# A change to a kernel

A Trainium2 kernel in raw Bass. Each change is traced through the code before it is run; then its result is given, and at the end why.

## The inputs

The reference program's inputs, by name, type and shape:

~~~text
L0_attn_x: float32 [8, 512, 128]
L0_attn_norm_w: float32 [128]
L0_attn_in_proj_w: float32 [772, 128]
L0_attn_conv_w: float32 [256, 1, 4]
L0_attn_conv_b: float32 [256]
L0_attn_A_log: float32 [4]
L0_attn_D: float32 [4]
L0_attn_dt_bias: float32 [4]
L0_attn_out_proj_w: float32 [128, 256]
L0_ffn_Wg: float32 [8, 128]
L0_ffn_W1: float32 [8, 512, 128]
L0_ffn_b1: float32 [8, 512]
L0_ffn_Wo: float32 [128, 256]
L0_ffn_bo: float32 [128]
L1_attn_ln_w: float32 [128]
L1_attn_ln_b: float32 [128]
L1_attn_Wh: float32 [128, 512]
L1_attn_bh: float32 [512]
L1_attn_Wqk: float32 [128, 128]
L1_attn_bqk: float32 [128]
L1_attn_qk_w: float32 [4, 128]
L1_attn_qk_b: float32 [4, 128]
L1_attn_rel_table: float32 [32]
L1_attn_Wout: float32 [256, 128]
L1_attn_bout: float32 [128]
L1_ffn_w_gate: int32 [384, 128]
L1_ffn_w_up: int32 [384, 128]
L1_ffn_w_down: int32 [128, 384]
~~~

## The kernel

This version passes the check below. Parts that the changes do not touch are left out, as marked.

~~~python
import concourse.bass as bass
from concourse import mybir
from contextlib import ExitStack
ALU = mybir.AluOpType
ACT = mybir.ActivationFunctionType
AX = mybir.AxisListType
F32 = mybir.dt.float32
F32R = mybir.dt.float32r
BF16 = mybir.dt.bfloat16
I32 = mybir.dt.int32
U32 = mybir.dt.uint32
P = 128
SEQS, TOK = 8, 512
CH = TOK // P
NT = SEQS * CH
HEADS, HD = 4, 64
INNER = HEADS * HD
EXPERTS, HID = 8, 256
GROUP = 32
FFN = 384
LN_EPS, RMS_EPS, TOP_EPS = 1e-5, 1e-6, 1e-9
FAR = -1e30
GATE_AT = (0, 1, 5, 11, 12, 14, 15, 16, 17, 19, 22, 23)
GATE_STEPS = 25
def t5_buckets():
# ... lines 26 to 33 stand in the diff
            return ctx.enter_context(nc.sbuf_tensor(name, shape, dt))
        def sem(name):
            return ctx.enter_context(nc.semaphore(name))
# ... lines 37 to 40 left out
        ps = ctx.enter_context(nc.psum_tensor("ps", [P, 8, 512], F32))
        def bank(b):
            return ps[:, b, :]
        ident = sb("ident", [P, P])
        identb = sb("identb", [P, P], BF16)
        negavg = sb("negavg", [P, P])
        avgrow = sb("avgrow", [1, P])
        cumneg = sb("cumneg", [P, P])
        allneg = sb("allneg", [P, P])
        far4 = sb("far4", [P, HEADS, P], BF16)
        mhalf = sb("mhalf", [P, 2, CH])
        iota8 = sb("iota8", [P, EXPERTS])
        iota8i = sb("iota8i", [P, EXPERTS], I32)
        near = sb("near", [P, P])
        before = sb("before", [P, P])
# ... lines 56 to 96 stand in the diff
        add = sb("add", [P, CH, P])
        stats_t = sb("stats_t", [P, CH, 6])
        mv = sb("mv", [P, CH, 2])
# ... lines 100 to 110 left out
        scratch = nc.dram_tensor("rel_scratch", [GROUP * 65], F32, kind="Internal").ap()
        early = ExitStack()
        def sb(name, shape, dt=F32):
            return early.enter_context(nc.sbuf_tensor(name, shape, dt))
# ... lines 115 to 118 left out
        NC = NT * HEADS
# ... lines 120 to 126 left out
        b1r = work[0:1]
# ... lines 128 to 137 left out
        sm = tails
# ... lines 139 to 141 left out
        cparts = wdtx[:, 0:3 * NC // 2].bitcast(BF16).rearrange("p (q n) -> p q n", q=3)
# ... lines 143 to 146 left out
        def sb(name, shape, dt=F32):
            return ctx.enter_context(nc.sbuf_tensor(name, shape, dt))
# ... lines 149 to 173 left out
        x_loaded, w1_loaded, weights_loaded, rel_written, rel_loaded = (
            sem(n) for n in ("x_loaded", "w1_loaded", "weights_loaded", "rel_written", "rel_loaded"))
        consts, zeroed, fillers = sem("consts"), sem("zeroed"), sem("fillers")
        set_v, set_t, set_a, set_g = sem("set_v"), sem("set_t"), sem("set_a"), sem("set_g")
        rows_moved, out_stored = sem("rows_moved"), sem("out_stored")
        zT_stashed = [sem(f"zT_stashed{k}") for k in range(2)]
# ... lines 180 to 185 left out
        fold_made, folded, w1hi_made, w1lo_made, dt_made = (
            sem(n) for n in ("fold_made", "folded", "w1hi_made", "w1lo_made", "dt_made"))
        step_v, step_a = sem("step_v"), sem("step_a")
        expA_made, cum_in_psum, cum_copied, parts_made, partsT_in_psum, shifted_made, wlo_made, resD_made = (
            sem(n) for n in ("expA_made", "cum_in_psum", "cum_copied", "parts_made", "partsT_in_psum", "shifted_made",
                             "wlo_made", "resD_made"))
# ... lines 192 to 195 left out
        G_made, T_made, D_made, E_made, M_made, dtx_made, btok_made, wdtx_made = (
            sem("A_" + n) for n in ("G", "T", "D", "E", "M", "dtx", "btok", "wdtx"))
# ... lines 198 to 205 left out
            sem("C_" + n) for n in ("kv", "kvs", "o", "og", "out", "cz", "czb"))
        gu_made, sg_made, hf_made, dn_made = (
            sem("D_" + n) for n in ("gu", "sg", "hf", "dn"))
# ... lines 209 to 215 stand in the diff
            engine.wait_ge(semaphore, value).then_inc(waited, 1)
        @block.sync
        def _(sp):
            def x_pair(j):
                sp.dma_start(X[:].rearrange("p (j two) c d -> p j (two c) d", two=2)[:, j],
                             x_pairs[j].rearrange("(c p) d -> p c d", p=P)).then_inc(x_loaded, 16)
            def w1_pair(j):
                sp.dma_start(w1.rearrange("p (j two) n -> p j two n", two=2)[:, j], w1_pairs[j].rearrange("e p n -> p e n")).then_inc(w1_loaded, 16)
            def stash(i, par):
                sp.wait_ge(hi_made, i + 1)
                sp.dma_start(XT_hi[:, i, :].bitcast(F32), ZT_hi[par][:].bitcast(F32)).then_inc(zT_stashed[par], 16)
                wait_apart(sp, lo_made, i + 1)
# ... lines 228 to 247 stand in the diff
                for q in range(3):
                    sp.dma_start(parts[3 * head + q:3 * head + q + 1, :, :], cpartsT[head:P:HEADS, q, :])\
                      .then_inc(rows_moved, 16)
            sp.wait_ge(shifted_made, 2 + len(set(BUCKETS[16:])))
            sp.dma_start(scratch.rearrange("(p n) -> p n", n=65), shifted[:]).then_inc(rel_written, 16)
            sp.wait_ge(rel_written, 16)
            sp.wait_ge(fillers, 1)
            for g in range(P // GROUP):
                sp.dma_start(near[GROUP * g:GROUP * (g + 1), GROUP * g:GROUP * (g + 1)],
                             scratch[0:GROUP * 64].rearrange("(p n) -> p n", n=64)[:, 0:GROUP])\
                  .then_inc(rel_loaded, 16)
            with sp.Fori(0, SEQS) as i:
                sp.wait_ge(x_final, i + 1)
                sp.dma_start(out[i].rearrange("(c p) d -> p c d", p=P), X[:, i]).then_inc(out_stored, 16)
            sp.wait_ge(out_stored, 16 * SEQS)
        NROWS = 16 * 3 * HEADS
        STEPS, STEPS_RES = (4, 4, 5, 3), 3
        @block.gpsimd
        def _(pool):
            pool.memset(ident[:], 0.0).then_inc(set_g, 1)
            pool.memset(negavg[:], -1.0 / P).then_inc(set_g, 1)
            pool.memset(avgrow[:], 1.0 / P).then_inc(set_g, 1)
            pool.memset(mhalf[:], -0.5).then_inc(set_g, 1)
            pool.memset(allneg[:], -1.0).then_inc(set_g, 1)
# ... lines 272 to 276 left out
            pool.iota(iota8i[:], pattern=[[1, EXPERTS]], base=0, channel_multiplier=0).then_inc(consts, 1)
            pool.wait_ge(consts, 3)
            pool.tensor_copy(iota8[:], iota8i[:]).then_inc(consts, 1)
            pool.tensor_copy(identb[:], ident[:]).then_inc(consts, 1)
            def scales(stage, i, done):
# ... lines 282 to 290 left out
                pool.tensor_scalar(vars_t[:, 0], v, LN_EPS, None, ALU.add).then_inc(pool_step, 1)
# ... lines 292 to 302 left out
                else:
# ... lines 304 to 306 left out
                    pool.tensor_scalar(shift[:], prod[:], 1.0, None, ALU.add).then_inc(scale_made, 1)
# ... lines 308 to 311 left out
            def res_scales(stage, i, done):
# ... lines 313 to 316 left out
                pool.tensor_scalar(rvar[:], rmv[:, :, 1], LN_EPS, None, ALU.add).then_inc(pool_step, 1)
# ... lines 318 to 323 left out
            pool.wait_ge(set_a, 1)
            pool.tensor_tensor(w_in_lo[:], w_in[:], w_in_hi[:].bitcast(F32), ALU.subtract).then_inc(wlo_made, 1)
            with pool.Fori(1, SEQS) as i:
# ... lines 327 to 332 left out
            pool.affine_select(out=headrows[:], in_=headrows[:], compare_op=ALU.is_ge, fill=0.0, base=0,
                               pattern=[[-3, HEADS], [0, P]], channel_multiplier=1).then_inc(set_g, 1)
            pool.affine_select(out=far4[:], in_=far4[:], compare_op=ALU.is_ge, fill=FAR, base=0,
                               pattern=[[0, HEADS], [1, P]], channel_multiplier=-1).then_inc(set_g, 1)
            pool.wait_ge(set_g, 10)
            pool.affine_select(out=headrows[:], in_=headrows[:], compare_op=ALU.is_ge, fill=0.0, base=2,
                               pattern=[[3, HEADS], [0, P]], channel_multiplier=-1).then_inc(set_g, 1)
# ... lines 340 to 343 left out
            pool.memset(before[:], 1.0 / GROUP).then_inc(fillers, 1)
            pool.wait_ge(fillers, 2)
# ... lines 346 to 352 stand in the diff
            pool.affine_select(out=near[:], in_=near[:], compare_op=ALU.is_ge, fill=FAR, base=0,
                               pattern=[[1, P]], channel_multiplier=-1).then_inc(fillers, 1)
            def decayedA(i, c):
                pool.wait_ge(dtx_made, i * CH + c + 1)
                pool.wait_ge(S_made, i * 3 + c)
                pool.tensor_tensor(wdtx[:].rearrange("p (h d) -> p h d", h=HEADS),
                                   dtx[:, c % 2].rearrange("p (h d) -> p h d", h=HEADS),
                                   etail_t[:, i, c, :].unsqueeze(2).to_broadcast([P, HEADS, HD]), ALU.mult)\
                    .then_inc(wdtx_made, 1)
            def stepA(i, c, par, done, first=False, last=False):
                if c + 1 < CH - 1:
                    decayedA(i, c + 1)
                    pool.wait_ge(st_made, i * 3 + c + 1)
                    pool.tensor_tensor(Sd[:].rearrange("p (h d) -> p h d", h=HEADS),
                                       St[:].rearrange("p (h d) -> p h d", h=HEADS),
                                       dec_t[:, i, c + 1, :].unsqueeze(2).to_broadcast([P, HEADS, HD]), ALU.mult)\
# ... lines 369 to 394 left out
            def stageB(i, done, nxt, first=False):
                for c in range(CH):
                    t = i * CH + c
                    pool.wait_ge(g_made, t * EXPERTS + 4 + BCREDIT)
                    b = gb[:, c % 2]
                    pool.tensor_tensor(b[:, 0:2], b[:, 0:2], b[:, 2:4], ALU.add).then_inc(half_made, 1)
                    if c == 0:
                        done = scales(*nxt, done)
                    pool.wait_ge(g_made, t * EXPERTS + 8 + BCREDIT)
                    pool.tensor_tensor(b[:, 4:6], b[:, 4:6], b[:, 6:8], ALU.add).then_inc(half_made, 1)
                    pool.wait_ge(half_made, t * 3 + 2)
                    pool.tensor_tensor(b[:, 0:2], b[:, 0:2], b[:, 4:6], ALU.add).then_inc(half_made, 1)
# ... lines 407 to 434 left out
            def lastD(i):
                pool.wait_ge(ladd_made, (i + 1) * CH)
                pool.tensor_tensor(X[:, i], X[:, i], last_add[:], ALU.add).then_inc(x_final, 1)
# ... lines 438 to 457 left out
        def _(act):
            def hi(stage, i, par, free, value):
# ... lines 460 to 462 left out
                act.activation(ZT_hi[par][:], bank(5), ACT.Copy).then_inc(hi_made, 1)
# ... lines 464 to 472 left out
            def residual(stage, i, tiles=range(CH)):
# ... lines 474 to 477 left out
                for c in tiles:
                    act.activation(add[:, c], RES[:, i, c], ACT.Identity, bias=res_shift[:, i, c:c + 1],
                                   scale=res_rstd[:, i, c:c + 1]).then_inc(add_made, 1)
# ... lines 481 to 510 stand in the diff
            def stage0(i, par, first=False, last=False):
                if not first:
                    act.wait_ge(dt_made, i - 1)
                hi(0, i, par, None if first else zT_stashed[par], (i - par) * 16)
                if not last:
                    z(0, i + 1)
                w1_part(i)
            z(0, 0)
            for par in range(2):
                stage0(par, par, first=True)
            with act.Fori(2, SEQS - 3, 2) as i:
                stage0(i, 0)
                stage0(i + 1, 1)
            stage0(SEQS - 2, 0)
            stage0(SEQS - 1, 1, last=True)
            act.wait_ge(step_v, 1)
            act.activation(sm[:, 1], sm[:, 0], ACT.Abs).then_inc(step_a, 1)
            act.wait_ge(step_a, 1)
            act.activation(sm[:, 2], sm[:, 1], ACT.Exp, scale=-1.0).then_inc(step_a, 1)
            def small(a):
                return a[:].rearrange("p s c h -> p (s c h)")
            act.wait_ge(cum_copied, 2)
# ... lines 533 to 541 stand in the diff
                act.activation(u[:, half], bank(half), ACT.Identity, bias=convb[:, half:half + 1],
                               scale=convw[:, half, 3:4]).then_inc(tap_made, 1)
# ... lines 544 to 548 left out
            def bcA(i, n):
# ... lines 550 to 555 left out
                act.activation((Bf, Cf)[n][:], bank(n), ACT.Copy).then_inc(bc_made, 1)
# ... lines 557 to 561 left out
            def decayA(i, c):
# ... lines 563 to 565 left out
                if c < CH - 1:
                    act.wait_ge(dtx_made, i * CH + c + 1)
                    act.wait_ge(S_made, i * 3 + c)
                    act.activation(Btok[:], bank(3)[:, INNER:INNER + P], ACT.Copy).then_inc(btok_made, 1)
            def stepA(i, c, par, first=False, last=False):
# ... lines 571 to 585 left out
                if last:
# ... lines 587 to 590 left out
                    if c == 3:
                        hi(1, 0, 0, zT_stashed[0], 16 * SEQS)
                if not first:
                    wait_apart(act, resA_made, (i - 1) * CH + c + 1)
                input_z(i, c, z1_made)
# ... lines 596 to 601 stand in the diff
                tanhA(0, half, 0, None)
            bcA(0, 0)
            tzA(0, 0, 0, None)
# ... lines 605 to 610 stand in the diff
                stageA(i + 1, 0)
            stageA(SEQS - 1, 1, last=True)
# ... lines 613 to 616 left out
            def accT_copy(t):
                act.wait_ge(accT_in_psum, t + 1)
                act.wait_ge(moe_made, t)
                act.activation(accT[:], bank(6)[:, 0:HID].rearrange("p (k n) -> p k n", k=2), ACT.Copy)\
                    .then_inc(accT_made, 1)
            def stageB(i, par, nxt, after, first=False, last=False):
                for c in range(CH):
                    t = i * CH + c
                    for e in range(EXPERTS):
                        n = t * EXPERTS + e
                        act.wait_ge(h_made, n + 1)
                        act.wait_ge(g_made, n + 1)
                        act.activation(sig[:, e % 4], bank(e % 4)[:, HID:2 * HID], ACT.Sigmoid).then_inc(sig_made, 1)
# ... lines 630 to 665 left out
            def kvC(i, c):
                act.wait_ge(kv_made, i * 3 + c + 1)
                act.wait_ge(o_made, i * 2)
                act.activation(kvs[:, c], bank(3)[:, 0:HID], ACT.Copy, scale=1.0 / GROUP).then_inc(kvs_made, 1)
            def stageC(i, par, nxt, last=False):
# ... lines 671 to 673 left out
                act.activation(lkt[:].rearrange("p c d -> p (c d)"), bank(2), ACT.Copy).then_inc(lkt_made, 1)
# ... lines 675 to 705 left out
            def residD(i):
                wait_apart(act, dn_made, i + 1)
                act.activation(RES[:, i].rearrange("p c d -> p (c d)"), bank(7), ACT.Copy).then_inc(resD_made, 1)
# ... lines 709 to 735 left out
        def _(dve):
            def apart(semaphore, value):
                wait_apart(dve, semaphore, value)
            def stats(stage, i):
                bn_stats(stage, i)
                bn_aggr(stage, i)
# ... lines 742 to 754 left out
            def x_add(stage, i):
                n = (stage - 1) * SEQS + i
                dve.wait_ge(add_made, (n + 1) * CH)
                dve.tensor_tensor(X[:, i], X[:, i], add[:], ALU.add).then_inc(x_new, 1)
            def lo(stage, i, par):
# ... lines 760 to 782 left out
            dve.memset(credit[:, 1:2], 0.0).then_inc(hf_made, DCREDIT)
            dve.wait_ge(x_loaded, 16)
# ... lines 785 to 799 stand in the diff
                dve.wait_ge(fold_made, i + 1)
                dve.tensor_tensor(w1[:, i, :], w1[:, i, :], bank(par), ALU.add).then_inc(folded, 1)
            stage0(0, 0, first=True)
            stage0(1, 1)
# ... lines 804 to 810 stand in the diff
            th3 = lambda a: a.rearrange("p (t h) -> p t h", h=HEADS)
            flat = lambda a: a[:].rearrange("p s c h -> p (s c h)")
            steps = [0]
            def step(ins):
                steps[0] += 1
                ins.then_inc(step_v, 1)
                dve.wait_ge(step_v, steps[0])
            dve.wait_ge(dt_made, SEQS)
            step(dve.tensor_tensor(th3(sm[:, 0]), th3(bank(2)[:, 0:NC]), cb(dtb[:]), ALU.add))
            dve.wait_ge(step_a, 2)
            step(dve.tensor_scalar(sm[:, 5], sm[:, 2], 2.0, None, ALU.add))
            step(dve.reciprocal(sm[:, 6], sm[:, 5]))
            step(dve.tensor_tensor(sm[:, 7], sm[:, 2], sm[:, 6], ALU.mult))
            step(dve.tensor_tensor(sm[:, 5], sm[:, 7], sm[:, 7], ALU.mult))
            step(dve.tensor_scalar(sm[:, 6], sm[:, 5], 1.0 / 15, None, ALU.mult))
            for k in (13, 11, 9, 7, 5, 3):
                step(dve.scalar_tensor_tensor(sm[:, 6], sm[:, 6], 1.0 / k, sm[:, 5], ALU.add, ALU.mult))
            step(dve.scalar_tensor_tensor(sm[:, 6], sm[:, 6], 1.0, sm[:, 7], ALU.add, ALU.mult))
            step(dve.tensor_scalar(sm[:, 1], sm[:, 0], 0.0, None, ALU.max))
            step(dve.scalar_tensor_tensor(flat(dt_t), sm[:, 6], 2.0, sm[:, 1], ALU.mult, ALU.add))
            dve.wait_ge(expA_made, 1)
            step(dve.tensor_tensor(th3(sm[:, 7]), th3(flat(dt_t)), cb(expA[:]), ALU.mult))
            assert steps[0] == 16
            dve.wait_ge(cum_in_psum, 2)
            dve.tensor_copy(sm[:, 3], bank(3)[:, 0:NC]).then_inc(cum_copied, 1)
            dve.wait_ge(cum_copied, 1)
            dve.tensor_tensor(sm[:, 4], bank(4)[:, 0:NC], sm[:, 3], ALU.subtract).then_inc(cum_copied, 1)
            dve.tensor_copy(cparts[:, 0], sm[:, 3]).then_inc(parts_made, 1)
            dve.wait_ge(parts_made, 1)
            dve.tensor_tensor(sm[:, 5], sm[:, 3], cparts[:, 0], ALU.subtract).then_inc(parts_made, 1)
            dve.wait_ge(parts_made, 2)
            dve.tensor_copy(cparts[:, 1], sm[:, 5]).then_inc(parts_made, 1)
            dve.wait_ge(parts_made, 3)
            dve.tensor_tensor(sm[:, 6], sm[:, 5], cparts[:, 1], ALU.subtract).then_inc(parts_made, 1)
            dve.wait_ge(parts_made, 4)
            dve.tensor_copy(cparts[:, 2], sm[:, 6]).then_inc(parts_made, 1)
# ... lines 847 to 873 stand in the diff
                return a[:, i, c, :].unsqueeze(2).to_broadcast([P, HEADS, HD])
            def convA(i, half):
                dve.wait_ge(tap_made, i * 2 + half + 1)
                for k in range(1, 4):
                    if k > 1:
                        dve.wait_ge(conv_made, i * 6 + 3 * half + k - 1)
                    dve.scalar_tensor_tensor(u[:, half, k:], bank(half)[:, 0:TOK - k], convw[:, half, 3 - k:4 - k],
                                             u[:, half, k:], ALU.mult, ALU.add).then_inc(conv_made, 1)
            def xcA(i, par):
                for half in range(2):
                    dve.wait_ge(th_made, i * 2 + half + 1)
                    dve.scalar_tensor_tensor(xc[par][:, half], xc[par][:, half], 1.0, u[:, half], ALU.add, ALU.mult)\
                       .then_inc(xc_made, 1)
            def gzA(i, par, half):
                dve.wait_ge(tz_made, i * 2 + half + 1)
                dve.scalar_tensor_tensor(gz[par][:, half], gz[par][:, half], 1.0, bank(1 - half), ALU.add, ALU.mult)\
# ... lines 890 to 903 left out
            def residA(t, i, c):
                dve.wait_ge(out_made, t + 1)
                dve.wait_ge(z1_made, t + 1)
                dve.tensor_tensor(RES[:, i, c], z1[:, c], bank(7)[:, 0:P], ALU.add).then_inc(resA_made, 1)
            def yfA(t, c, par, ring):
# ... lines 909 to 911 left out
                for half in range(2):
                    dve.scalar_tensor_tensor(yf[:, c % 2, half], xc[par][:, half, cols(c)], dskip[:, half:half + 1],
                                             bank(2)[:, cols(half)], ALU.mult, ALU.add).then_inc(yf_made, 1)
            def stepA(i, c, par, first=False, last=False):
# ... lines 916 to 924 left out
                if c == 0:
                    dve.tensor_copy(ytok[:, c % 2], bank(6)[:, 0:INNER]).then_inc(y_made, 1)
# ... lines 927 to 929 left out
                if c == 0:
                    dve.wait_ge(S_made, i * 3 + 1)
                    dve.tensor_copy(St[:], bank(7)[:, 0:INNER]).then_inc(st_made, 1)
                elif c < CH - 1:
                    dve.wait_ge(S_made, i * 3 + c + 1)
                    dve.wait_ge(sd_made, i * 2 + c)
                    dve.tensor_tensor(St[:], Sd[:], bank(7)[:, 0:INNER], ALU.add).then_inc(st_made, 1)
                if c > 0:
                    dve.wait_ge(y1_made, i * 3 + c)
                    dve.tensor_tensor(ytok[:, c % 2], ytok[:, c % 2], bank(6)[:, 0:INNER], ALU.add).then_inc(y_made, 1)
# ... lines 940 to 952 left out
                if last:
# ... lines 954 to 958 left out
                    if c == 3:
                        lo(1, 0, 0)
                if c == 1 and not first:
                    rbn_stats(1, i - 1)
                if c == 2 and not first:
                    rbn_aggr(1, i - 1)
# ... lines 965 to 975 stand in the diff
            with dve.Fori(1, SEQS - 2, 2) as i:
                stageA(i, 1)
# ... lines 978 to 983 left out
            def gateB(i, par, part):
                g = [i * GATE_STEPS + GATE_AT[part]]
# ... lines 986 to 990 left out
                def bc(a):
                    return a.to_broadcast([P, CH, EXPERTS])
                below, sg1, sg2, ex = (ge[:, k] for k in range(4))
                total, both, first, sum2 = (gs[:, k] for k in range(4))
                e2 = ex[:, :, EXPERTS]
# ... lines 996 to 1042 left out
            def accB(t, k, free):
# ... lines 1044 to 1046 left out
                dve.tensor_tensor(acc[k][:], gb[:, k, 0], gb[:, k, 1], ALU.add).then_inc(acc_made, 1)
# ... lines 1048 to 1055 left out
            def stageB(i, par, first=False, last=False):
                for c in range(CH):
                    t = i * CH + c
                    for e in range(EXPERTS):
                        dve.wait_ge(sig_made, t * EXPERTS + e + 1)
# ... lines 1061 to 1109 left out
            def stageC(i, par, nxt, first=False, last=False):
# ... lines 1111 to 1117 left out
                dve.tensor_tensor(lin, bank(7).rearrange("p (c i) -> p c i", c=CH),
                                  before[:].unsqueeze(1).to_broadcast([P, CH, P]), ALU.mult).then_inc(att_made, 1)
# ... lines 1120 to 1123 left out
                dve.tensor_tensor(at[:, 0], at[:, 0], at[:, 1], ALU.add).then_inc(att_made, 1)
# ... lines 1125 to 1175 left out
        def _(pe):
# ... lines 1177 to 1190 left out
            def zt(par, c=None):
                part = slice(0, TOK) if c is None else cols(c)
                return ZT_hi[par][:, part], ZT_lo[par][:, part]
            pe.wait_ge(consts, 5)
            def stage0(i, par):
                zT(0, i, None, None)
                pe.wait_ge(w1_loaded, (i + 2) * 8 if par == 0 else (i + 1) * 8)
                pe.wait_ge(early_loaded, 16 * NEARLY)
                pe.wait_ge(folded, max(i - 1, 0) if isinstance(i, int) else i - 1)
                pe.matmul(bank(par), negavg[:], w1[:, i, :], start=True, stop=False)
                pe.matmul(bank(par), avgrow[:], b1r[:, i, :], start=False, stop=True).then_inc(fold_made, 1)
                pe.wait_ge(lo_made, i + 1)
                pe.wait_ge(wlo_made, 1)
                for c in range(CH):
                    ins = split3(bank(2)[:, 0:NC].rearrange("p (s c h) -> p s c h", s=SEQS, c=CH)[:, i, c, :], zt(par, c),
                                 (w_in_hi[:, 768:772], w_in_lo[:, 768:772]))
                ins.then_inc(dt_made, 1)
            for par in range(2):
                stage0(par, par)
# ... lines 1210 to 1232 stand in the diff
                        (bc_made, i * 2 + 1), (gz_made, i * 2 + 1)][k]
                if not (k < 2 and isinstance(i, int) and i == 0):
                    pe.wait_ge(*used)
                col = PROJ[k]
                split3(bank(k % 2), (w_in_hi[:, col:col + P], w_in_lo[:, col:col + P]),
                       (XT_hi[:, i, :], XT_lo[:, i, :])).then_inc(proj_made, 1)
            def chunk_in(i, c, par):
# ... lines 1240 to 1247 left out
                if c < CH - 1:
                    ins = pe.transpose(bank(3)[:, INNER:INNER + P], Bf[:, cols(c)], ident[:])
                ins.then_inc(T_made, 1)
                pe.wait_ge(E_made, t)
                pe.matmul(bank(4), identb[:], far4[:].rearrange("p h i -> p (h i)"), start=True, stop=False)
# ... lines 1253 to 1274 left out
            def stepA(i, c, par, first=False, last=False):
# ... lines 1276 to 1289 left out
                if c < CH - 1:
# ... lines 1291 to 1294 left out
                    pe.matmul(bank(7)[:, 0:INNER], Btok[:], wdtx[:], start=True, stop=True).then_inc(S_made, 1)
                if not last:
                    for k in ((0,), (1,), (2, 3, 4), (5,))[c]:
                        projA(i + 1, k)
# ... lines 1299 to 1308 left out
                if c == CH - 1 and last:
                    zT(1, 0, M_made, NT)
# ... lines 1311 to 1326 stand in the diff
                stageA(i + 1, 0)
            stageA(SEQS - 1, 1, last=True)
# ... lines 1329 to 1333 left out
            def logitsB(i, par):
                pe.wait_ge(lo_made, SEQS + i + 1)
                pe.wait_ge(gate_v, i * GATE_STEPS)
                for c in range(CH):
                    ins = split3(bank(4)[:, c * EXPERTS:(c + 1) * EXPERTS], zt(par, c), (wg_hi[:], wg_lo[:]))
# ... lines 1339 to 1345 left out
            def moe_out(t, i, c):
# ... lines 1347 to 1349 left out
                for h in range(2):
                    ins = pe.matmul(bank(7)[:, cols(c)], accT[:, h], w_o[:, h], start=h == 0, stop=h == 1)
                ins.then_inc(moe_made, 1)
            def stageB(i, par, first=False, last=False):
                for c in range(CH):
                    t = i * CH + c
                    for e in range(EXPERTS):
                        pe.wait_ge(g_made, t * EXPERTS + e + 1)
# ... lines 1358 to 1363 left out
                        if e == 5 and c == 1:
                            zT(*((2, 0) if last else (1, i + 1)), None, None)
# ... lines 1366 to 1372 stand in the diff
                stageB(i, 1)
                stageB(i + 1, 0)
# ... lines 1375 to 1378 left out
            def w4p(a, b):
                return w4_hi[:, a:b], w4_lo[:, a:b]
            def projC(i, par, n):
# ... lines 1382 to 1385 left out
                elif n in (1, 4):
# ... lines 1387 to 1390 left out
                    for c in range(2):
                        ins = split3(bank(3 + k)[:, c * HID:(c + 1) * HID], zt(par, 2 * k + c), w4p(0, HID))
# ... lines 1393 to 1409 left out
            def stageC(i, par, nxt, first=False, last=False):
# ... lines 1411 to 1435 left out
                for half in range(2):
                    for c in range(CH):
                        dst = bank(6 + half)[:, cols(c)]
# ... lines 1439 to 1445 left out
            pe.wait_ge(wlo_made, 4)
# ... lines 1447 to 1457 left out
            def down(i, par):
                pe.wait_ge(hf_made, (i + 1) * 3 + DCREDIT)
                pe.wait_ge(resD_made, i)
                for c in range(CH):
                    for m in range(3):
                        ins = pe.matmul(bank(7)[:, cols(c)], hf[par][:, m, cols(c)], wdn[:, m], start=m == 0, stop=m == 2)
                ins.then_inc(dn_made, 1)
            def stageD(i, par, first=0, last=0):
                pe.wait_ge(lo_made, 3 * SEQS + i + 1)
                for m in range(3):
                    pe.wait_ge(hf_made, i * 3 + m + 1)
                    for b, col in ((m, m * P), ((3, 4, 6)[m], FFN + m * P)):
                        ins = split3(bank(b), (wff_hi[:, col:col + P], wff_lo[:, col:col + P]), zt(par))
# ... lines 1471 to 1477 left out
            with pe.Fori(2, SEQS - 3, 2) as i:
                stageD(i, 0)
                stageD(i + 1, 1)
# ... lines 1481 to 1488 stand in the diff
           L1_attn_rel_table, L1_attn_Wout, L1_attn_bout, L1_ffn_w_gate, L1_ffn_w_up, L1_ffn_w_down):
# ... lines 1490 to 1511 stand in the diff
        a = np.ascontiguousarray(arrays[name])
        in_map[f"in_{name}"] = a
        args.append(nc.dram_tensor(f"in_{name}", a.shape, mybir.dt.from_np(a.dtype), kind="ExternalInput").ap())
    out = nc.dram_tensor("out", (SEQS, TOK, P), F32, kind="ExternalOutput").ap()
    build(nc, *args, out)
    return run_bass_kernel_spmd(nc, [in_map], core_ids=[0]).results[0]["out"]
~~~

## The check

Each version is built for the chip and then run in the instruction-level simulator with its race detector on. The run must end, and the outputs must be finite and agree with the reference within bounds. A version can fail by a data race, a semaphore race, a deadlock, NaN or inf, wrong values, a read of memory that it has not written, or a refusal by the build. The simulator fills memory that was never written with NaN and refuses most reads of bytes that still belong to an earlier tile.

## Change 1, to the kernel above

~~~diff
--- before.py
+++ after.py
@@ -26,8 +26,7 @@
     import math
     return [n if n < 16 else min(31, 16 + int(math.log(n / 16) / math.log(8) * 16)) for n in range(GROUP)]
 BUCKETS = t5_buckets()
-def build(nc, x_in, norm_w, in_wT, conv_w, conv_b, A_log, D_skip, dt_bias, out_wT, WgT, W1T, b1, WoT, bo,
-          ln_w, ln_b, Wh, bh, Wqk, bqk, qk_w, qk_b, rel, Wout, bout, wgT, wuT, wdT, out):
+def build(nc, x_in, vectors, rows, in_wT, W1T, b1, squares, W4, b4, Wff, out):
     ctx = ExitStack()
     with ctx:
         def sb(name, shape, dt=F32):
@@ -56,41 +55,33 @@
         w_in = sb("w_in", [P, 772])
         w_in_hi = sb("w_in_hi", [P, 772], F32R)
         w_in_lo = sb("w_in_lo", [P, 772], F32R)
-        normw = sb("normw", [P, 1])
-        convw = sb("convw", [P, 2, 4])
-        convb = sb("convb", [P, 2])
-        dskip = sb("dskip", [P, 2])
-        alog = sb("alog", [P, HEADS])
-        dtb = sb("dtb", [P, HEADS])
-        w_out = sb("w_out", [P, 2, P])
         w1 = RES[:].rearrange("p s c d -> p s (c d)")
         w1_hi = sb("w1_hi", [P, EXPERTS, 512], F32R)
         w1_lo = sb("w1_lo", [P, EXPERTS, 512], F32R)
-        wg = sb("wg", [P, EXPERTS])
         wg_hi = sb("wg_hi", [P, EXPERTS], F32R)
         wg_lo = sb("wg_lo", [P, EXPERTS], F32R)
-        w_o = sb("w_o", [P, 2, P])
-        bo_rows = sb("bo_rows", [P, P])
-        w4 = sb("w4", [P, 640])
+        columns = sb("columns", [P, 23])
+        normw, convb, dskip, lnw, lnb = (columns[:, a:b] for a, b in ((0, 1), (9, 11), (11, 13), (13, 14), (14, 15)))
+        convw = columns[:, 1:9].rearrange("p (h k) -> p h k", h=2)
+        qkw, qkb = columns[:, 15:19], columns[:, 19:23]
+        shared = sb("shared", [P, 296])
+        alog, dtb, table = shared[:, 0:4], shared[:, 4:8], shared[0:GROUP, 8:40]
+        bo_rows, bout_rows = shared[:, 40:168], shared[:, 168:296]
+        out_weights = sb("out_weights", [P, 6, P])
+        w_out, w_o, w_att = (out_weights[:, 2 * k:2 * k + 2] for k in range(3))
+        w4 = sb("w4", [P, 648])
+        wg = w4[:, 640:648]
         w4s = sb("w4s", [P, 640])
         w4_hi = sb("w4_hi", [P, 640], F32R)
         w4_lo = sb("w4_lo", [P, 640], F32R)
         b4r = sb("b4r", [1, 640])
-        lnw = sb("lnw", [P, 1])
-        lnb = sb("lnb", [P, 1])
         lnb_avg = sb("lnb_avg", [P, P])
-        qkw = sb("qkw", [P, 4])
-        qkb = sb("qkb", [P, 4])
-        w_att = sb("w_att", [P, 2, P])
-        bout_rows = sb("bout_rows", [P, P])
-        table = sb("table", [GROUP, 32])
         shifted = sb("shifted", [GROUP, 65])
-        wff = sb("wff", [P, 2 * FFN])
-        wff_i = wff[:].bitcast(I32)
+        wffn = sb("wffn", [P, 3 * FFN])
+        wffn_i = wffn[:].bitcast(I32)
+        wff, wdn = wffn[:, 0:2 * FFN], wffn[:, 2 * FFN:].rearrange("p (m n) -> p m n", m=3)
         wff_hi = sb("wff_hi", [P, 2 * FFN], F32R)
         wff_lo = sb("wff_lo", [P, 2 * FFN], F32R)
-        wdn = sb("wdn", [P, 3, P])
-        wdn_i = wdn[:].bitcast(I32)
         ZT_hi = [sb(f"ZT_hi{k}", [P, TOK], F32R) for k in range(2)]
         ZT_lo = [sb(f"ZT_lo{k}", [P, TOK], F32R) for k in range(2)]
         Z = sb("Z", [P, CH, P])
@@ -209,7 +200,7 @@
         block = ctx.enter_context(nc.Block())
         def cols(c):
             return slice(c * P, (c + 1) * P)
-        NEARLY, NLOADS = 5, 24
+        NEARLY, NLOADS = 4, 4
         BCREDIT = 4
         DCREDIT = 3
         def wait_apart(engine, semaphore, value):
@@ -228,20 +219,31 @@
                 sp.dma_start(XT_lo[:, i, :].bitcast(F32), ZT_lo[par][:].bitcast(F32)).then_inc(zT_stashed[par], 16)
             x_pairs = x_in.rearrange("(j two) t d -> j (two t) d", two=2)
             w1_pairs = W1T.rearrange("(j two) p n -> j two p n", two=2)
+            def next_x(j):
+                sp.wait_ge(x_loaded, 16 * j)
+                x_pair(j)
+            def next_w1(j):
+                sp.wait_ge(w1_loaded, 16 * j)
+                w1_pair(j)
             x_pair(0)
-            for dst, src in ((normw[:], norm_w), (w_in[:], in_wT), (b1r.rearrange("p e n -> p (e n)"), b1),
-                             (alog[:], A_log.to_broadcast([P, HEADS])), (dtb[:], dt_bias.to_broadcast([P, HEADS]))):
+            for dst, src in ((columns[:], vectors), (w_in[:], in_wT), (shared[:], rows.to_broadcast([P, 296])),
+                             (b1r.rearrange("p e n -> p (e n)"), b1)):
                 sp.dma_start(dst, src).then_inc(early_loaded, 16)
             w1_pair(0)
-            with sp.Fori(0, SEQS // 2 - 1) as j:
-                wait_apart(sp, x_loaded, (j + 1) * 16)
-                x_pair(j + 1)
-                wait_apart(sp, w1_loaded, (j + 1) * 16)
-                w1_pair(j + 1)
-                for par in range(2):
-                    stash(2 * j + par, par)
-            for par in range(2):
-                stash(SEQS - 2 + par, par)
+            next_x(1)
+            next_w1(1)
+            next_x(2)
+            for dst, src in ((out_weights[:], squares.rearrange("k p n -> p k n")), (w4[:], W4), (b4r[:], b4),
+                             (wffn_i, Wff)):
+                sp.dma_start(dst, src).then_inc(weights_loaded, 16)
+            stash(0, 0)
+            next_w1(2)
+            stash(1, 1)
+            next_x(3)
+            next_w1(3)
+            with sp.Fori(2, SEQS - 1, 2) as i:
+                stash(i, 0)
+                stash(i + 1, 1)
             sp.wait_ge(fillers, 1)
             sp.wait_ge(parts_made, 6)
             for head in range(HEADS):
@@ -346,7 +348,7 @@
             for g in range(P // GROUP):
                 pool.memset(before[GROUP * g:GROUP * (g + 1), 0:GROUP * (g + 1)], 0.0).then_inc(fillers, 1)
             pool.wait_ge(fillers, 2 + P // GROUP)
-            for n, (lo, w, hi) in enumerate(((wg_lo, wg, wg_hi), (w4_lo, w4s, w4_hi), (wff_lo, wff, wff_hi))):
+            for n, (lo, w, hi) in enumerate(((wff_lo, wff, wff_hi), (w4_lo, w4s, w4_hi), (wg_lo, wg, wg_hi))):
                 pool.wait_ge(set_a, n + 2)
                 pool.tensor_tensor(lo[:], w[:], hi[:].bitcast(F32), ALU.subtract).then_inc(wlo_made, 1)
             pool.wait_ge(rel_loaded, 16 * (P // GROUP))
@@ -481,30 +483,10 @@
             def input_z(i, c, made):
                 act.activation(z1[:, c], X[:, i, c], ACT.Identity, bias=x_shift[:, i, c:c + 1],
                                scale=x_rstd[:, i, c:c + 1]).then_inc(made, 1)
-            loads = [
-                (convw[:], conv_w), (convb[:], conv_b),
-                (w_out[:], out_wT.rearrange("(k p) n -> p k n", p=P)), (wg[:], WgT),
-                (w_o[:], WoT.rearrange("(k p) n -> p k n", p=P)),
-                (bo_rows[:], bo.to_broadcast([P, P])), (bout_rows[:], bout.to_broadcast([P, P])),
-                (table[:], rel.to_broadcast([GROUP, 32])),
-                (w4[:, 0:512], Wh), (w4[:, 512:640], Wqk), (b4r[:, 0:512], bh), (b4r[:, 512:640], bqk),
-                (lnw[:], ln_w), (lnb[:], ln_b), (qkw[:], qk_w), (qkb[:], qk_b),
-                (wff_i[:, 0:FFN], wgT), (wff_i[:, FFN:2 * FFN], wuT),
-                (wdn_i, wdT.rearrange("(k p) n -> p k n", p=P)),
-                (w_att[:], Wout.rearrange("(k p) n -> p k n", p=P)),
-            ]
-            for half in range(2):
-                for q in range(2):
-                    head = 2 * half + q
-                    loads.append((dskip[HD * q:HD * q + HD, half:half + 1],
-                                  D_skip[:, head:head + 1].to_broadcast([HD, 1])))
-            assert len(loads) == NLOADS
             act.wait_ge(early_loaded, 16 * NEARLY)
             act.activation(expA[:], alog[:], ACT.Exp).then_inc(expA_made, 1)
             act.wait_ge(set_v, 1)
             act.activation(w_in_hi[:], w_in[:], ACT.Copy).then_inc(set_a, 1)
-            for dst, src in loads:
-                act.dma_start(dst, src).then_inc(weights_loaded, 16)
             def w1_part(i):
                 wait_apart(act, folded, i + 1)
                 act.activation(w1_hi[:, i, :], w1[:, i, :], ACT.Copy).then_inc(w1hi_made, 1)
@@ -533,9 +515,6 @@
             act.activation(small(ecum_t), sm[:, 3], ACT.Exp).then_inc(step_a, 1)
             act.activation(small(etail_t), sm[:, 4], ACT.Exp).then_inc(step_a, 1)
             act.activation(small(dec_t), bank(4)[:, 0:NC], ACT.Exp).then_inc(step_a, 1)
-            for n, (h, w) in enumerate(((wg_hi, wg), (w4_hi, w4s), (wff_hi, wff))):
-                act.wait_ge(set_v, (7, 9, 10)[n])
-                act.activation(h[:], w[:], ACT.Copy).then_inc(set_a, 1)
             def tapA(i, half):
                 act.wait_ge(proj_made, i * 6 + half + 1)
                 act.wait_ge(xc_made, i * 2)
@@ -596,6 +575,7 @@
             def stageA(i, par, first=False, last=False):
                 for c in range(CH):
                     stepA(i, c, par, first, last)
+            act.wait_ge(set_v, 3)
             for half in range(2):
                 tapA(0, half)
             for half in range(2):
@@ -605,6 +585,9 @@
             tzA(0, 1, 0, None)
             bcA(0, 1)
             decayA(0, 0)
+            for n, (h, w) in enumerate(((wff_hi, wff), (w4_hi, w4s), (wg_hi, wg))):
+                act.wait_ge(set_v, (7, 9, 10)[n])
+                act.activation(h[:], w[:], ACT.Copy).then_inc(set_a, 1)
             stageA(0, 0, first=True)
             with act.Fori(1, SEQS - 2, 2) as i:
                 stageA(i, 1)
@@ -785,15 +768,16 @@
             stats(0, 0)
             dve.wait_ge(early_loaded, 16 * NEARLY)
             dve.tensor_scalar(w_in[:], w_in[:], normw[:], None, ALU.mult).then_inc(set_v, 1)
+            stats(0, 1)
             def w1lo(i):
                 dve.wait_ge(w1hi_made, i + 1)
                 dve.tensor_tensor(w1_lo[:, i, :], w1[:, i, :], w1_hi[:, i, :].bitcast(F32), ALU.subtract)\
                    .then_inc(w1lo_made, 1)
             def stage0(i, par, first=False, last=False):
                 if not last:
-                    if par == 1:
-                        dve.wait_ge(x_loaded, (i + 3) * 8)
-                    stats(0, i + 1)
+                    if par == 0:
+                        dve.wait_ge(x_loaded, (i + 4) * 8)
+                    stats(0, i + 2)
                 lo(0, i, par)
                 if not first:
                     w1lo(i - 1)
@@ -804,7 +788,7 @@
             with dve.Fori(2, SEQS - 3, 2) as i:
                 stage0(i, 0)
                 stage0(i + 1, 1)
-            stage0(SEQS - 2, 0)
+            stage0(SEQS - 2, 0, last=True)
             stage0(SEQS - 1, 1, last=True)
             w1lo(SEQS - 1)
             cb = lambda a: a.unsqueeze(1).to_broadcast([P, NT, HEADS])
@@ -847,27 +831,27 @@
             dve.wait_ge(partsT_in_psum, 1)
             dve.tensor_copy(cpartsT[:], bank(6).bitcast(BF16)[:, 0:3 * P].rearrange("p (q n) -> p q n", q=3))\
                .then_inc(parts_made, 1)
-            dve.wait_ge(weights_loaded, 16 * NLOADS)
             dve.tensor_scalar(convw[:], convw[:], 0.5, None, ALU.mult).then_inc(set_v, 1)
             dve.tensor_scalar(convb[:], convb[:], 0.5, None, ALU.mult).then_inc(set_v, 1)
-            dve.tensor_scalar(w_out[:], w_out[:], 0.5, None, ALU.mult).then_inc(set_v, 1)
-            dve.tensor_scalar(w4s[:], w4[:], lnw[:], None, ALU.mult).then_inc(set_v, 1)
-            dve.tensor_scalar(lnb_avg[:], allneg[:], lnb[:], -1.0 / P, ALU.mult, ALU.mult).then_inc(set_v, 1)
-            dve.memset(shifted[:], 0.0).then_inc(shifted_made, 1)
-            dve.wait_ge(shifted_made, 1)
-            root = float(P) ** 0.5
-            dve.tensor_scalar(shifted[:, 0:16], table[:, 0:16], root, None, ALU.mult).then_inc(shifted_made, 1)
-            for k in sorted(set(BUCKETS[16:])):
-                first, many = BUCKETS.index(k), BUCKETS.count(k)
-                dve.tensor_scalar(shifted[:, first:first + many], table[:, k:k + 1].to_broadcast([GROUP, many]), root,
-                                  None, ALU.mult).then_inc(shifted_made, 1)
-            dve.wait_ge(set_t, 1)
-            dve.tensor_tensor(wg[:], wg[:], bank(6)[:, 0:EXPERTS], ALU.add).then_inc(set_v, 1)
-            dve.wait_ge(set_t, 2)
-            dve.tensor_tensor(w4s[:, 0:512], w4s[:, 0:512], bank(0), ALU.add).then_inc(set_v, 1)
-            dve.tensor_tensor(w4s[:, 512:640], w4s[:, 512:640], bank(1)[:, 0:P], ALU.add).then_inc(set_v, 1)
-            dve.tensor_copy(wff[:], wff_i).then_inc(set_v, 1)
-            dve.tensor_copy(wdn[:], wdn_i).then_inc(set_v, 1)
+            def other_weights():
+                dve.wait_ge(weights_loaded, 16 * NLOADS)
+                dve.tensor_scalar(w_out[:], w_out[:], 0.5, None, ALU.mult).then_inc(set_v, 1)
+                dve.tensor_scalar(w4s[:], w4[:, 0:640], lnw[:], None, ALU.mult).then_inc(set_v, 1)
+                dve.tensor_scalar(lnb_avg[:], allneg[:], lnb[:], -1.0 / P, ALU.mult, ALU.mult).then_inc(set_v, 1)
+                dve.memset(shifted[:], 0.0).then_inc(shifted_made, 1)
+                dve.wait_ge(shifted_made, 1)
+                root = float(P) ** 0.5
+                dve.tensor_scalar(shifted[:, 0:16], table[:, 0:16], root, None, ALU.mult).then_inc(shifted_made, 1)
+                for k in sorted(set(BUCKETS[16:])):
+                    first, many = BUCKETS.index(k), BUCKETS.count(k)
+                    dve.tensor_scalar(shifted[:, first:first + many], table[:, k:k + 1].to_broadcast([GROUP, many]),
+                                      root, None, ALU.mult).then_inc(shifted_made, 1)
+                dve.tensor_copy(wffn[:], wffn_i).then_inc(set_v, 1)
+            def add_biases():
+                dve.wait_ge(set_t, 1)
+                dve.tensor_tensor(w4s[:, 0:512], w4s[:, 0:512], bank(7), ALU.add).then_inc(set_v, 1)
+                dve.tensor_tensor(w4s[:, 512:640], w4s[:, 512:640], bank(6)[:, 0:P], ALU.add).then_inc(set_v, 1)
+                dve.tensor_tensor(wg[:], wg[:], bank(6)[:, P:P + EXPERTS], ALU.add).then_inc(set_v, 1)
             def heads(a):
                 return a.rearrange("p (h d) -> p h d", h=HEADS)
             def byhead(a, i, c):
@@ -965,11 +949,13 @@
             def stageA(i, par, first=False, last=False):
                 for c in range(CH):
                     stepA(i, c, par, first, last)
-            for half in range(2):
-                convA(0, half)
+            convA(0, 0)
+            convA(0, 1)
+            other_weights()
             xcA(0, 0)
             gzA(0, 0, 0)
             gzA(0, 0, 1)
+            add_biases()
             chunk_in(0, 0)
             decayed(0, 0)
             stageA(0, 0, first=True)
@@ -1210,23 +1196,14 @@
             with pe.Fori(2, SEQS - 1, 2) as i:
                 stage0(i, 0)
                 stage0(i + 1, 1)
-            pe.wait_ge(step_v, 16)
-            pe.matmul(bank(3)[:, 0:NC], cumneg[:], sm[:, 7], start=True, stop=True).then_inc(cum_in_psum, 1)
-            pe.matmul(bank(4)[:, 0:NC], allneg[:], sm[:, 7], start=True, stop=True).then_inc(cum_in_psum, 1)
-            pe.wait_ge(parts_made, 5)
-            for q in range(3):
-                ins = pe.transpose(bank(6).bitcast(BF16)[:, q * P:(q + 1) * P], cparts[:, q], identb[:])
-            ins.then_inc(partsT_in_psum, 1)
-            pe.wait_ge(weights_loaded, 16 * NLOADS)
-            pe.wait_ge(parts_made, 6)
-            pe.matmul(bank(6)[:, 0:EXPERTS], negavg[:], wg[:], start=True, stop=True).then_inc(set_t, 1)
-            pe.wait_ge(set_v, 6)
-            for b, part in ((0, slice(0, 512)), (1, slice(512, 640))):
-                dst = bank(b)[:, 0:part.stop - part.start]
-                pe.matmul(dst, lnb_avg[:], w4[:, part], start=True, stop=False)
-                pe.matmul(dst, avgrow[:], b4r[:, part], start=False, stop=False)
-                ins = pe.matmul(dst, negavg[:], w4s[:, part], start=False, stop=True)
-            ins.then_inc(set_t, 1)
+            def bias_products():
+                pe.wait_ge(set_v, 6)
+                pe.wait_ge(parts_made, 6)
+                for dst, part in ((bank(7), slice(0, 512)), (bank(6)[:, 0:P], slice(512, 640))):
+                    pe.matmul(dst, lnb_avg[:], w4[:, part], start=True, stop=False)
+                    pe.matmul(dst, avgrow[:], b4r[:, part], start=False, stop=False)
+                    pe.matmul(dst, negavg[:], w4s[:, part], start=False, stop=True)
+                pe.matmul(bank(6)[:, P:P + EXPERTS], negavg[:], wg[:], start=True, stop=True).then_inc(set_t, 1)
             PROJ = [256, 384, 512, 0, 128, 640]
             def projA(i, k):
                 used = [(gz_made, i * 2), (bc_made, i * 2), (conv_made, i * 6 + 3), (conv_made, i * 6 + 6),
@@ -1311,16 +1288,28 @@
             def stageA(i, par, first=False, last=False):
                 for c in range(CH):
                     stepA(i, c, par, first, last)
+            pe.wait_ge(folded, SEQS)
+            pe.wait_ge(zT_stashed[0], 32)
+            projA(0, 0)
+            projA(0, 1)
+            pe.wait_ge(step_v, 16)
+            pe.matmul(bank(3)[:, 0:NC], cumneg[:], sm[:, 7], start=True, stop=True).then_inc(cum_in_psum, 1)
+            pe.matmul(bank(4)[:, 0:NC], allneg[:], sm[:, 7], start=True, stop=True).then_inc(cum_in_psum, 1)
+            pe.wait_ge(parts_made, 5)
+            for q in range(3):
+                ins = pe.transpose(bank(6).bitcast(BF16)[:, q * P:(q + 1) * P], cparts[:, q], identb[:])
+            ins.then_inc(partsT_in_psum, 1)
+            for k in range(2, 6):
+                projA(0, k)
+            bias_products()
             for k in range(2):
                 pe.wait_ge(zT_stashed[k], 16 * SEQS)
-            pe.wait_ge(set_v, 11)
-            for k in range(6):
-                projA(0, k)
             pairsA(0)
             pe.wait_ge(rows_moved, NROWS)
             pe.wait_ge(fillers, 1)
             pe.wait_ge(step_a, 5)
             chunk_in(0, 0, 0)
+            pe.wait_ge(set_v, 10)
             stageA(0, 0, first=True)
             with pe.Fori(1, SEQS - 2, 2) as i:
                 stageA(i, 1)
@@ -1366,7 +1355,7 @@
                         if e == 2 and c == 2 and not last:
                             logitsB(i + 1, 1 - par)
             pe.wait_ge(w1lo_made, SEQS)
-            pe.wait_ge(wlo_made, 2)
+            pe.wait_ge(wlo_made, 4)
             logitsB(0, 0)
             stageB(0, 0, first=True)
             with pe.Fori(1, SEQS - 2, 2) as i:
@@ -1481,8 +1470,7 @@
             stageD(SEQS - 2, 0, last=1)
             stageD(SEQS - 1, 1, last=2)
             down(SEQS - 1, 1)
-_INS = ["x", "norm_w", "in_wT", "conv_w", "conv_b", "A_log", "D", "dt_bias", "out_wT", "WgT", "W1T", "b1", "WoT", "bo",
-        "ln_w", "ln_b", "Wh", "bh", "Wqk", "bqk", "qk_w", "qk_b", "rel", "Wout", "bout", "wgT", "wuT", "wdT"]
+_INS = ["x", "vectors", "rows", "in_wT", "W1T", "b1", "squares", "W4", "b4", "Wff"]
 def kernel(L0_attn_x, L0_attn_norm_w, L0_attn_in_proj_w, L0_attn_conv_w, L0_attn_conv_b, L0_attn_A_log, L0_attn_D,
            L0_attn_dt_bias, L0_attn_out_proj_w, L0_ffn_Wg, L0_ffn_W1, L0_ffn_b1, L0_ffn_Wo, L0_ffn_bo, L1_attn_ln_w,
            L1_attn_ln_b, L1_attn_Wh, L1_attn_bh, L1_attn_Wqk, L1_attn_bqk, L1_attn_qk_w, L1_attn_qk_b,
@@ -1490,22 +1478,28 @@
     import numpy as np
     import concourse.bacc as bacc
     from concourse.bass_utils import run_bass_kernel_spmd
-    def row(a):
-        return np.asarray(a).reshape(1, -1)
-    def col(a):
-        return np.asarray(a).reshape(-1, 1)
+    def row(*arrays):
+        return np.concatenate([np.asarray(a).reshape(1, -1) for a in arrays], 1)
     def T(a):
         return np.asarray(a).T
+    def halves(a):
+        a = np.asarray(a)
+        return a.reshape((2, P) + a.shape[1:]).swapaxes(0, 1).reshape(P, -1)
+    def columns(a):
+        return np.asarray(a).reshape(P, -1)
     arrays = dict(
-        x=L0_attn_x, norm_w=col(L0_attn_norm_w), in_wT=T(L0_attn_in_proj_w),
-        conv_w=np.asarray(L0_attn_conv_w).reshape(2, P, 4).transpose(1, 0, 2),
-        conv_b=np.asarray(L0_attn_conv_b).reshape(2, P).T, A_log=row(L0_attn_A_log), D=row(L0_attn_D),
-        dt_bias=row(L0_attn_dt_bias), out_wT=T(L0_attn_out_proj_w), WgT=T(L0_ffn_Wg),
-        W1T=np.asarray(L0_ffn_W1).transpose(0, 2, 1), b1=np.asarray(L0_ffn_b1).reshape(1, EXPERTS, 2 * HID),
-        WoT=T(L0_ffn_Wo), bo=row(L0_ffn_bo), ln_w=col(L1_attn_ln_w), ln_b=col(L1_attn_ln_b), Wh=L1_attn_Wh,
-        bh=row(L1_attn_bh), Wqk=L1_attn_Wqk, bqk=row(L1_attn_bqk), qk_w=T(L1_attn_qk_w), qk_b=T(L1_attn_qk_b),
-        rel=row(L1_attn_rel_table), Wout=L1_attn_Wout, bout=row(L1_attn_bout), wgT=T(L1_ffn_w_gate),
-        wuT=T(L1_ffn_w_up), wdT=T(L1_ffn_w_down))
+        x=L0_attn_x,
+        vectors=np.concatenate([
+            columns(L0_attn_norm_w), halves(np.asarray(L0_attn_conv_w).reshape(INNER, 4)), halves(L0_attn_conv_b),
+            halves(np.repeat(np.asarray(L0_attn_D), HD)), columns(L1_attn_ln_w), columns(L1_attn_ln_b),
+            T(L1_attn_qk_w), T(L1_attn_qk_b)], 1),
+        rows=row(L0_attn_A_log, L0_attn_dt_bias, L1_attn_rel_table, L0_ffn_bo, L1_attn_bout),
+        in_wT=T(L0_attn_in_proj_w), W1T=np.asarray(L0_ffn_W1).transpose(0, 2, 1), b1=row(L0_ffn_b1),
+        squares=np.concatenate([T(L0_attn_out_proj_w), T(L0_ffn_Wo), np.asarray(L1_attn_Wout)]).reshape(6, P, P),
+        W4=np.concatenate([np.asarray(L1_attn_Wh), np.asarray(L1_attn_Wqk), T(L0_ffn_Wg)], 1),
+        b4=row(L1_attn_bh, L1_attn_bqk),
+        Wff=np.concatenate([T(L1_ffn_w_gate), T(L1_ffn_w_up),
+                            T(L1_ffn_w_down).reshape(3, P, P).transpose(1, 0, 2).reshape(P, FFN)], 1))
     nc = bacc.Bacc("TRN2", target_bir_lowering=False, num_devices=1)
     in_map, args = {}, []
     for name in _INS:
~~~

### Trace

1. Hunks in order.
- Signature: 28 inputs become 11, packed on the host.
- SBUF: `columns` [P,23], `shared` [P,296], `out_weights` [P,6,P], `w4` [P,648] with `wg` at 640:648, `wffn` [P,1152] with `wff` and `wdn` views.
- `NEARLY` 5 to 4, `NLOADS` 24 to 4.
- sync: loop replaced by `next_x`, `next_w1`, the weight loads, and stashes in order.
- pool: order of `wlo_made` is now wff, w4, wg.
- act: weight loads removed; hi copies moved after `decayA(0, 0)`; `act.wait_ge(set_v, 3)` added before `tapA`.
- dve: statistics run two sequences ahead; weight work split into `other_weights` and `add_biases`.
- pe: bias products use banks 7 and 6; `projA(0, 0)` and `projA(0, 1)` come before the cumulative matmuls (banks 3, 4) and the `cparts` transposes (bank 6).
- pe: `set_v` 10 before stageA, `wlo_made` 4 before `logitsB`. Host packing.

2. Packing against views. `vectors`: norm 1 (0:1), conv_w halves 2*4=8 (1:9), conv_b 2 (9:11), D 2 (11:13), ln_w 13, ln_b 14, qk_w 4 (15:19), qk_b 4 (19:23). The sum is 23. `halves` of [256,4] gives [2,128,4], swapped to [128,2,4], matching `"p (h k) -> p h k"`. D repeated 64 times gives channel head*64+d, half = head//2, as the old loads did. `rows`: 4+4+32*4? `rel` was `row(L1_attn_rel_table)` broadcast to `[GROUP, 32]`, so 32 entries; 4+4+32+128+128 = 296. This agrees.

3. `squares`: out_wT [256,128], WoT [256,128], Wout [256,128] give 768 rows, reshaped (6,P,P); `"k p n -> p k n"` puts pair k at 2k:2k+2, as before. `Wff`: 384+384+384 = 1152; the down part is [384,128] to (3,P,P), transposed to [P,3,P], matching `(m n)`. `b1` is now [1,4096], matching `"p e n -> p (e n)"`. `wffn_i` receives an I32 source, as `wff_i` and `wdn_i` did. `W4` concatenates 512+128+8 = 648. Shapes close.

4. Normalised views: `normw[:]`, `alog[:]`, `w1` style AP slicing works on APs. `convw[:, half, 3:4]` on a rearranged AP is fine. SBUF growth is nil: old pieces become the same bytes.

5. sync queue against x and w1 counts. `x_pair(0)`, early loads, `w1_pair(0)`, `next_x(1)` waits x_loaded 16, `next_w1(1)` waits 16, `next_x(2)` waits 32. One transfer at a time is in flight per semaphore, so each multiple of 16 means landed. Then `stash(0, 0)` waits `hi_made` 1 and `lo_made` 1; `next_w1(2)` waits w1_loaded 32; `stash(1, 1)`; `next_x(3)` waits 48; `next_w1(3)` waits 48. `early_loaded` and `weights_loaded` are waited only at their full totals of 64.

6. Does anything wait for x beyond what sync can supply? DVE: `stats(0, 0)` after x_loaded 16, then `stats(0, 1)` in the same pair. `stage0(0,0)`: par 0 waits (0+4)*8 = 32 and runs `stats(0, 2)`; `stage0(1,1)` runs `stats(0, 3)`, same pair 1. `stage0(2,0)` waits 48, stats 4. `stage0(4,0)` waits 64, stats 6; `stage0(5,1)` stats 7. The loop `Fori(2, 5, 2)` covers 2 and 4. The last two use `last=True`: 6 and 7 skip. All eight statistics are made. The x_loaded 48 DMA is issued before any stash. x_loaded 64 needs `stash(1, 1)`, thus `lo(0,1)`, which DVE does in `stage0(1, 1)`, before the 64 wait at i=4. No cycle.

7. Does running statistics two ahead overwrite a buffer that is still in use? `stats_t` and `mv` are single buffers; `bn_stats` and `bn_aggr` are left out (lines 742 to 754). Pool's `scales(stage, i, done)` reads variances, lines 282 to 290 left out. With the old order, `stats(0, 1)` preceded `lo(0, 0)`; now `stats(0, 2)` precedes `lo(0, 0)` too. If `bn_stats` holds a wait on pool having taken the last `mv`, as `rmv` suggests, pool's progress on stage 0 does not depend on DVE beyond statistics and, through `set_a` 1, the `w_in` scaling at `set_v` 1 in the printed lines. The waits sit in unseen lines, so nothing is charged here.

8. w1 chain. PE `stage0(i, par)` waits w1_loaded (i+2)*8 for par 0, else (i+1)*8: 16, 16, 32, 32, 48... Pair 2 is issued after `stash(0, 0)`, needing `lo_made` 1, which needs zT(0,0) from PE `stage0(0)`: `zT` precedes the waits. `next_w1(3)` needs `stash(1, 1)`, whose zT(0,1) is PE `stage0(1)`, ahead of the 64 wait at i=6. DVE `stage0(1,1)` does `lo` before `w1lo(0)`. PE `pe.wait_ge(lo_made, i + 1)` and `wlo_made` 1 are met by pool's w_in subtraction after `set_a` 1. Closed. Parallel stashing: `zT_stashed[par]` takes 32 per stash, and act waits (i-par)*16: for i=2, 32. Matches.

9. PE early projections. `pe.wait_ge(folded, SEQS)` protects banks 0 and 1, since fold i reads bank(par). `zT_stashed[0], 32` is asked for XT_hi[:,0]: two DMAs of 16 for sequence 0. Could other increments reach 32 first? Stash 2 also increments `zT_stashed[0]`. It is issued only after `sp.wait_ge(hi_made, 3)`, and act's hi(0, 2) waits `zT_stashed[0]` at 32 before overwriting ZT, so both earlier DMAs had landed. A value of 32 therefore needs all of stash 0. `w_in_hi` and `w_in_lo` exist since `wlo_made` 1. Closed.

10. `projA(0,0)` and `(0,1)` skip `used`. Act `tapA(0, half)` reads banks 0 and 1 after `proj_made`, with convw and convb scaled at `set_v` 2 and 3. `act.wait_ge(set_v, 3)` closes this: set_v 1 is w_in, then convw, convb in DVE order. DVE convA reads convw on its own engine after `tap_made`, which follows act's wait on 3. The old set_v total is 11: w_in, convw, convb, w_out, w4s, lnb_avg, wg, two w4s, wff, wdn. The new: w_in 1, convw 2, convb 3, w_out 4, w4s 5, lnb_avg 6, wffn 7, w4s 8 and 9, wg 10. Act's `(7, 9, 10)[n]` for wff, w4s, wg matches.

11. Bank conflicts: cumulative matmuls write banks 3 and 4 after `step_v` 16; DVE then reads them. `dt` sits in bank 2, read by DVE at step 1. `projA(0, 2)` onwards, `bank(k % 2)`: k=2 waits `conv_made` 3, k=3 waits 6, k=4 `bc_made` 1, k=5 `gz_made` 1. Order of the PE issue: 2,3,4,5, then `bias_products`.
 Act: taps, tanhs, `bcA(0, 0)` (k=2 is 512, bank 0?), `tzA(0,0)`, `tzA(0,1)`, `bcA(0, 1)`.
 DVE: convA, `other_weights`, xcA, gzA(0), gzA(1), `add_biases`. k=5 waits `gz_made` 1, given by gzA(0,0,0), before `add_biases`. No cycle with `set_t` 1, issued after k=5.

12. Does `bcA(0, 1)` come before act's set_v 7 wait? Set_v 7 comes from `other_weights`, independent. Set_v 9 and 10 come from `add_biases`, needing `set_t`, needing PE past k=5. Act's `tzA` and `bcA(0, 0)` precede. `decayA(0, 0)`, left out in part, may wait on D products from PE `chunk_in(0, 0, 0)`, which comes after `bias_products`, not after act's hi copies. PE `chunk_in` writes `E_made`-gated bank 4; act's exponentials read bank 4 (`dec_t`) with `step_a` 5 waited. DVE `chunk_in(0, 0)` follows `add_biases`. No cycle shows.

13. Banks 7 and 6 in `bias_products`. Who last used them? Bank 6 held cparts transposes; the copy is `parts_made` 6, waited. Bank 7: no printed line of stage 0 uses it; act's hi reads `bank(5)`, so zT is bank 5. After the bias products, who overwrites banks 6 and 7 next? PE `pairsA(0)` and `chunk_in` precede `pe.wait_ge(set_v, 10)`; stageA writes bank 6 (y) and bank 7 (S) after it. `pairsA` is left out, but old code had `set_v` 11 ahead of it. The printed `chunk_in` uses banks 3 and 4; `yfA` reads bank 2.

14. In one bank 6, the accumulation group for `[:, 0:P]` finishes before the start=True matmul on `P:P+EXPERTS` clears only bits; data stays. `wg` is read raw by PE, and DVE changes it after `set_t`. `set_t` sits on the last matmul, and matmuls complete in program order, so all three results are ready. `w4s` is read by PE before DVE writes it. `w4` and `b4r` visibility: PE waits `set_v` 6, which follows DVE's `weights_loaded` 64; transitive. `wg`, in `w4`, likewise. Good.

15. Weights read later without set_v 11: `wdn` at set_v 7, `w_out` at 4, `bo_rows` in `shared` early; PE waited set_v 10. `w_att` is read by PE, which waited set_v 10, and `qkw`, in `columns`, by DVE, which waited `early_loaded`. Pool's wlo: `set_a` n+2 still orders each. `wlo_made` 4 = w_in + three; `logitsB` needs wg_lo, now last, and waits 4. `pe.wait_ge(wlo_made, 4)` for C already there.

16. Pool timing: pool waits `set_a` 2..4 before decayedA and stage A work. Act's `stageA` follows the hi copies, so no circle: pool's next need is `rel_loaded`, which sync gives after `rel_written`; `shifted_made` comes from `other_weights`. Sync's `parts_made` 6 precedes; DVE makes it before convA. Then `rows_moved` gates PE `chunk_in`. Sync waits `shifted_made` after moving rows. `near` writing by DMA waits `fillers` 1. No cycle. Also `shifted` needs `table` as view [0:32, 8:40]; start partition 0. Fine.

17. Aliasing: `cparts` sits in `wdtx`, `sm` in `tails`, `b1r` in `work[0:1]`. Early xc, u, or tz writes now occur while `sm` and cparts are live. Act's `tapA` comes after all its exponentials; DVE convA after the cparts copies; PE reads `cparts` before `partsT_in_psum`, which DVE awaited. `u` writes by act begin after `set_v` 3, and set_v 2, 3 follow DVE's wait on `partsT_in_psum`. `b1r` reads end at `folded` 8, before projections. Closed, whichever buffer `work` aliases.

18. Weighing: no fault found in the printed lines. The riskiest access is the bias products into banks 6 and 7, closed by `pe.wait_ge(parts_made, 6)` and `pe.wait_ge(set_v, 10)`; next is the two-ahead statistics, whose waits are in left-out lines. The forecast is a pass, with remaining risk in those unseen waits, as a race or a cycle.

Verdict before the run: it passes the check (chance of passing: 66 in 100).

### Result

The version passed the check.

## Why change 1 passed

A near version failed with a data race:

~~~text
PsumBankConflict: PSUM bank conflict (core 0): DVE READ(ps) and the earlier PE WRITE(ps) both use PSUM bank 1, partitions 0-31, and nothing orders them: the earlier instruction is PE instruction #150 and engine DVE is only synchronized with PE instructions through #132.
Prior Instruction I-6942 :  PE Matmult out=[dt.float32@ps_set+512:[[4096, 128], [1, 512]]] in=[dt.float32r@XT_hi_set:[[4096, 128], [1, 512]], dt.float32r@w_in_lo_set+384:[[772, 128], [1, 128]]] start_tensor_calc=False stop_tensor_calc=True tile_size=(128, 128) tile_position=(0, 0)  update:S[A_proj]++1
[cut]
~~~

From that version to this one:

~~~diff
--- before.py
+++ after.py
@@ -1289,4 +1289,5 @@
                 for c in range(CH):
                     stepA(i, c, par, first, last)
+            pe.wait_ge(folded, SEQS)
             pe.wait_ge(zT_stashed[0], 32)
             projA(0, 0)
~~~

The change moves `projA(0, 0)` and `projA(0, 1)` ahead of the scan work, and for these two calls `projA` skips its `used` wait. They write PSUM banks 0 and 1, the same banks in which `stage0` leaves the folded biases that DVE adds with `bank(par)`.

Inside `stage0` PE waits only for `folded` to reach i-1. At i = 7 that is 6; the wait for `lo_made` 8, which DVE raises after its add of i = 6 (bank 0), covers that fold, but the fold of i = 7 (bank 1) may still be unread. `pe.wait_ge(zT_stashed[0], 32)` concerns only the stashed halves of sequence 0. What keeps it right is `pe.wait_ge(folded, SEQS)`: each of the eight DVE adds increments `folded` after reading its bank.

The near version lacks only that line. Its message names a PE write at `ps_set+512`, bank 1, from `XT_hi` at offset 0 and `w_in_lo_set+384`. Since `PROJ[1]` is 384, this is `projA(0, 1)`. The DVE read is likely the fold of i = 7, since `convA` is ordered behind `proj_made` and `tap_made`.

Before the change, `projA` came after `pe.wait_ge(step_v, 16)` and `pe.wait_ge(set_v, 11)`, and DVE reaches both counts after all folds. The rule, no unordered use of one bank and quadrant by two engines, is in the Trainium skill's PSUM page and in the message.

On a chip. No chip run of this version is shown, and a pass in the simulator leaves that open.

The trace in hindsight. The forecast was right. Step 9 decided it: it states that `folded` at `SEQS` protects banks 0 and 1 because fold i reads `bank(par)`, which is the line the near version lacks. Step 18 ranked the bias products as riskiest instead.

False steps: step 1, "28 inputs become 11": `_INS` now has 10 names. Step 14, "`w4s` is read by PE before DVE writes it": DVE first writes it at `set_v` 5, PE waits for 6, and only the bias addition comes after the read. Step 8 says pool's subtraction meets `lo_made` as well: the printed subtraction increments only `wlo_made`. Step 17, early writes "now occur while `sm` and `cparts` are live": its own next sentences show the opposite, since `tapA` follows act's exponentials and its wait for `set_v` 3, which DVE reaches after `partsT_in_psum`.

Step 7 rested on left-out statistics waits; steps 12, 13 and 15 rested partly on left-out `decayA`, `pairsA`, `chunk_in` and weight readers, and that stage 0 does not use bank 7 was inferred. The pass settles these for the simulator run only.

To carry over. When matmuls are moved earlier into PSUM banks that an earlier phase used, find the last reader of each bank on another engine and the wait that covers its final trips; a loop wait that lags, such as `folded` at i-1, leaves the last ones uncovered.
